# A change to a kernel

A Trainium2 kernel in raw Bass. Each change is traced through the code before it is run; then its result is given, and at the end why.

## The inputs

The reference program's inputs, by name, type and shape:

~~~text
L0_attn_x: float32 [4, 2048, 512]
L0_attn_ln_g: float32 [512]
L0_attn_ln_b: float32 [512]
L0_attn_W_qkv: float32 [512, 1536]
L0_attn_b_qkv: float32 [1536]
L0_attn_W_gate: float32 [512, 512]
L0_attn_b_gate: float32 [512]
L0_attn_W_proj: float32 [512, 512]
L0_attn_b_proj: float32 [512]
L0_ffn_U1: float32 [512, 128]
L0_ffn_V1: float32 [128, 2048]
L0_ffn_b1: float32 [2048]
L0_ffn_U2: float32 [2048, 128]
L0_ffn_V2: float32 [128, 512]
L0_ffn_b2: float32 [512]
~~~

## The kernel

This version passes the check below. Parts that the changes do not touch are left out, as marked.

~~~python
import concourse.bass as bass
from concourse import mybir
from contextlib import ExitStack
F32 = mybir.dt.float32
F32R = mybir.dt.float32r
ALU = mybir.AluOpType
ACT = mybir.ActivationFunctionType
AX = mybir.AxisListType
P = 128
BATCHES = 4
SEQ = 2048
DM = 512
HEAD = 32
DFF = 2048
RANK = 128
KT = DM // P
HPG = P // HEAD
FT = DFF // P
PAIRS = FT // 2
CHUNKS = BATCHES * SEQ // P
POSITIONS = SEQ // P
GROUP = 2 * P
GROUPS = CHUNKS // 2
EPS = 1e-5
NH = DM // HEAD
class Chunk:
    def __init__(self, p, off):
        self.p, self.off = p, off
        self.slot = off % 4
        self.half = off % 2
        m = 4 * p + off if isinstance(p, int) else None
        self.exists = m is None or 0 <= m < CHUNKS
        self.first = m is not None and m < BATCHES
        self.row = (p + off // 4) * P
    def done(self, per=1, i=1):
        return self.p * (4 * per) + (per * self.off + i)
    def dmas(self):
        return self.p * 16 + 16 * (self.off // 4 + 1)
class Group:
    def __init__(self, p, off):
        self.p, self.off = p, off
        g = 2 * p + off if isinstance(p, int) else None
        self.exists = g is None or 0 <= g < GROUPS
    def done(self, per=1, i=1):
        return self.p * (2 * per) + (per * self.off + i)
    def chunk(self, a):
        return Chunk(self.p, 2 * self.off + a)
def wait(eng, sem, value):
    if isinstance(value, int) and value <= 0:
        return
    eng.wait_ge(sem, value)
def is_last(p):
    return isinstance(p, int) and p == POSITIONS
def steps(step):
    for p in range(POSITIONS + 1):
        for b in range(BATCHES):
            step(p, b)
def block_kernel(nc, x, ln_g, ln_b, w_qkv, b_qkv, w_gate, b_gate, w_proj, b_proj,
                 u1, v1, b1, u2, v2, b2, out, carry_dram):
    ctx = ExitStack()
    with ctx:
        def sb(name, shape, dt=F32):
            return ctx.enter_context(nc.sbuf_tensor(name, shape, dt))
        def sb_over(name, over, shape, dt):
            with nc.sbuf_tensor(name, shape, F32) as first:
                pass
            return first, sb(over, shape, dt)
        def sem(name):
            return ctx.enter_context(nc.semaphore(name))
# ... lines 70 to 75 left out
        GATE, KEY, QUERY, VALUE = range(4)
        bias = sb("bias", [P, 4, DM])
# ... lines 78 to 86 left out
        x1s = sb("x1s", [P, 4, DM])
        zs = sb("zs", [P, DM])
        gate = sb("gate", [P, DM])
        keys = sb("keys", [P, 2, DM])
        values = sb("values", [P, 2, DM])
        queries = sb("queries", [P, DM])
# ... lines 93 to 102 left out
        query_t, key_t = sb("query_t", [P, KT, P]), sb("key_t", [P, KT, P])
        ot_hi, ot_lo = sb("ot_hi", [P, KT, P], F32R), sb("ot_lo", [P, KT, P], F32R)
        state_bd = sb("state_bd", [P, 4, KT, P])
        probs = sb("probs", [P, HPG, KT * P])
# ... lines 107 to 109 left out
        h_hi = sb("h_hi", [P, 2, 2 * GROUP], F32R)
        h_full, h_lo = sb_over("h_full", "h_lo", [P, 2, 2 * GROUP], F32R)
        lnb_wide = probs[:, 0, :].rearrange("p (k n) -> p k n", k=KT)
        def bank(name):
            return ctx.enter_context(nc.psum_tensor(name, [P, DM], F32))
        ps_a = bank("ps_a")
        ps_b = bank("ps_b")
        ps_t = bank("ps_t")
        ps_c = bank("ps_c")
        ps_d = bank("ps_d")
        ps_h = [bank("ps_h0"), bank("ps_h1")]
        ps_q = bank("ps_q")
        ps_scores = [ps_c, ps_d, ps_t, ps_a]
        names = """vectors_turned cols_ready stage_hi stage_lo stage_bias consts_pool state_zero
            biases late_biases vectors wide bias_ready
            x_stats x_small z_ready xb_ready tz_done zt_hi_ready zt_ready
            gate_done gate_evac gate_sig gate_scale_ready
            key_done key_steps key_ready key_hi_ready key_lo_ready
            query_done query_steps value_done value_ready
            sums_done den_steps tk_done key_t_ready tq_done query_t_ready
            scores_done probs_ready state_done state_ready ot_done ot_hi_ready ot_ready
            y_done x1_steps x1_small z1_ready x1b_ready tx_done x1t_hi_ready x1t_ready
            p_done pt_hi_ready pt_ready h_done h_full_ready h_hi_ready h_lo_ready
            qacc_done qt_hi_ready qt_ready result_done result_ready carry_in""".split()
        s = {n: sem(n) for n in names}
        x_in = [sem(f"x_in{i}") for i in range(4)]
        stored = [sem(f"stored{i}") for i in range(4)]
        carry_out = [sem(f"carry_out{i}") for i in range(4)]
        stage_in = [sem(f"stage_in{i}") for i in range(6)]
        wq_v = w_qkv.rearrange("(k p) n -> k p n", p=P)
        wg_v = w_gate.rearrange("(k p) n -> k p n", p=P)
        tiles = [(wg_v[k, :, :], wx_hi[:, k, GATE, :], wx_lo[:, k, GATE, :], None, None) for k in range(KT)]
        for group, third in ((KEY, 1), (QUERY, 0), (VALUE, 2)):
            tiles += [(wq_v[k, :, third * DM:(third + 1) * DM], wx_hi[:, k, group, :],
                       wx_lo[:, k, group, :], k, group) for k in range(KT)]
        wp_v = w_proj.rearrange("(k p) n -> k p n", p=P)
        tiles += [(wp_v[k, :, :], wp_hi[:, k, :], wp_lo[:, k, :], None, None) for k in range(KT)]
        flat = "p k n -> p (k n)"
        tiles.append((u1.rearrange("(k p) n -> p k n", p=P), u1_hi[:, :, :].rearrange(flat),
                      u1_lo[:, :, :].rearrange(flat), None, None))
        for i in range(FT // 4):
            four = slice(4 * i, 4 * i + 4)
            tiles.append((v1[:, i * DM:(i + 1) * DM], v1_hi[:, four, :].rearrange(flat),
                          v1_lo[:, four, :].rearrange(flat), None, None))
        for i in range(FT // 4):
            four = slice(4 * i, 4 * i + 4)
            tiles.append((u2[i * DM:(i + 1) * DM, :].rearrange("(k p) n -> p k n", p=P),
                          u2_hi[:, four, :].rearrange(flat), u2_lo[:, four, :].rearrange(flat), None, None))
        tiles.append((v2, v2_hi[:, :], v2_lo[:, :], None, None))
        FIRST = 4 * KT
        early_tiles = range(FIRST, FIRST + 3)
        late_tiles = [range(FIRST + 3, FIRST + 9), range(FIRST + 9, FIRST + 12), range(FIRST + 12, len(tiles))]
        def stage(t):
            i = t % 6
            return x1s[:, i, :] if i < 4 else h_full[:, i - 4, :]
        with_bias = [t for t, tile in enumerate(tiles) if tile[4] is not None]
        bias_order = [KEY, QUERY, VALUE]
        bias_banks = [ps_c, ps_d, ps_h[0]]
        block = ctx.enter_context(nc.Block())
        @block.sync
        def _(sp):
            def load_x(c):
                if not c.exists:
                    return
                wait(sp, s["x1_steps"], Chunk(c.p, c.off - 4).done(3, 1))
                sp.dma_start(xs[:, c.slot, :], x[c.slot, bass.ds(c.row, P), :]).then_inc(x_in[c.slot], 16)
            def store(c):
                sp.wait_ge(s["result_ready"], c.done())
                sp.dma_start(out[c.slot, bass.ds(c.row, P), :], x1s[:, c.slot, :]).then_inc(stored[c.slot], 16)
            at = 0
            for v, k in ((b1, FT), (ln_g, KT), (ln_b, KT)):
                sp.dma_start(vector_rows[at:at + k, :], v.rearrange("(k p) -> k p", p=P))\
                    .then_inc(s["vectors"], 16)
                at += k
            def load_tiles(ts):
                for t in ts:
                    src, slot = tiles[t][0], stage(t)
                    if t >= 6:
                        sp.wait_ge(s["stage_lo"], t - 5)
                        used = sum(w <= t - 6 for w in with_bias)
                        if used:
                            sp.wait_ge(s["stage_bias"], used)
                    dst = slot if len(src.shape) == 2 else slot.rearrange("p (k n) -> p k n", k=src.shape[1])
                    sp.dma_start(dst, src).then_inc(stage_in[t % 6], 16)
            load_x(Chunk(0, 0))
            load_tiles(range(8))
            load_x(Chunk(0, 1))
            load_tiles(range(8, FIRST))
            load_x(Chunk(0, 2))
            load_tiles(range(FIRST, FIRST + 6))
            def step(p, b):
                if isinstance(p, int) and 4 * p + b < 2:
                    load_tiles((range(FIRST + 6, FIRST + 9), range(FIRST + 9, len(tiles)))[b])
                if b % 2:
                    g = Group(p, (b - 5) // 2)
                    for a in range(2):
                        if g.exists:
                            store(g.chunk(a))
                c = Chunk(p, b)
                if c.exists:
                    sp.wait_ge(s["den_steps"], c.done(6, 2))
                    sp.dma_start(carry_dram[c.slot:c.slot + 1, :], key_sums[P - 1:P, :])\
                        .then_inc(carry_out[c.slot], 16)
                after = Chunk(p, b + 1)
                if after.exists and not after.first:
                    sp.wait_ge(carry_out[c.slot], c.dmas())
                    sp.dma_start(key_sums[:, :], carry_dram[after.slot:after.slot + 1, :].broadcast_to([P, DM]))\
                        .then_inc(s["carry_in"], 16)
                load_x(Chunk(p, b + 3))
            steps(step)
            for i in range(4):
                sp.wait_ge(stored[i], 16 * POSITIONS)
                sp.wait_ge(carry_out[i], 16 * POSITIONS)
        @block.gpsimd
        def _(pool):
            E = nc.gpsimd
            E.memset(causal, 1.0).then_inc(s["consts_pool"], 1)
            E.memset(ident[:, :], 0.0).then_inc(s["consts_pool"], 1)
            E.memset(minus_half[:, :], -0.5).then_inc(s["consts_pool"], 1)
            E.memset(eps_col[:, :], EPS).then_inc(s["consts_pool"], 1)
            E.memset(probs[:, 0, :], 1.0).then_inc(s["consts_pool"], 1)
            pool.wait_ge(s["consts_pool"], 5)
            E.affine_select(out=causal_r[:, :], in_=causal, compare_op=ALU.is_ge, fill=0.0, base=0,
                            pattern=[[1, P]], channel_multiplier=-1).then_inc(s["consts_pool"], 1)
            E.affine_select(out=ident[:, :], in_=ident[:, :], compare_op=ALU.not_equal, fill=1.0, base=0,
                            pattern=[[-1, P]], channel_multiplier=1).then_inc(s["consts_pool"], 1)
            pool.wait_ge(s["cols_ready"], 1)
            for k in range(KT):
                E.tensor_scalar(lnb_wide[:, k, :], lnb_wide[:, k, :], lnb_cols[:, k:k + 1], 0.0,
                                ALU.mult, ALU.add).then_inc(s["wide"], 1)
            def tiny(out_, a, b, op, sem_):
                E.tensor_tensor(out_, a, b, op).then_inc(sem_, 1)
# ... lines 242 to 258 left out
            def add_bias(c):
                if c.exists:
                    pool.wait_ge(s["z_ready"], c.done())
                    E.tensor_tensor(xs[:, c.slot, :], xs[:, c.slot, :], bias_proj[:, :], ALU.add)\
                        .then_inc(s["xb_ready"], 1)
            pool.wait_ge(s["consts_pool"], 7)
            small_stats(Chunk(0, 0))
            small_stats(Chunk(0, 1))
            pool.wait_ge(s["late_biases"], 16 * 2)
            add_bias(Chunk(0, 0))
            def h_tail(g, i):
                pool.wait_ge(s["h_hi_ready"], g.done(PAIRS, i + 1))
                E.tensor_tensor(h_lo[:, i % 2, :], h_full[:, i % 2, :], h_hi[:, i % 2, :].bitcast(F32),
                                ALU.subtract).then_inc(s["h_lo_ready"], 1)
            def step(p, b):
                n, c, d = Chunk(p, b), Chunk(p, b - 1), Chunk(p, b - 2)
                ffn = Group(p, (b - 3) // 2) if b % 2 else Group(p, (b - 4) // 2)
                pairs = range(4) if b % 2 else range(4, 8)
                if d.exists:
                    pool.wait_ge(s["z1_ready"], d.done())
                    E.tensor_tensor(x1s[:, d.slot, :], x1s[:, d.slot, :], bias_out[:, :], ALU.add)\
                        .then_inc(s["x1b_ready"], 1)
                if ffn.exists and b % 2 == 0 and not is_last(p):
                    h_tail(ffn, pairs[0])
                if n.exists:
                    eps_wide = eps_col[:, :].broadcast_to([P, DM])
                    pool.wait_ge(s["key_steps"], n.done(3, 3))
                    E.tensor_tensor(keys[:, n.half, :], keys[:, n.half, :], eps_wide, ALU.add)\
                        .then_inc(s["key_ready"], 1)
                if ffn.exists and not is_last(p):
                    if b % 2:
                        h_tail(ffn, pairs[0])
                    h_tail(ffn, pairs[1])
                add_bias(Chunk(p, b + 1))
                if n.exists:
                    pool.wait_ge(s["key_hi_ready"], n.done())
                    E.tensor_tensor(key_lo[:, :], keys[:, n.half, :], key_hi[:, :].bitcast(F32),
                                    ALU.subtract).then_inc(s["key_lo_ready"], 1)
                if ffn.exists and not is_last(p):
                    h_tail(ffn, pairs[2])
                    h_tail(ffn, pairs[3])
                if c.exists:
                    pool.wait_ge(s["x1_steps"], c.done(3, 3))
                    wait(pool, s["z1_ready"], d.done())
                    tiny(small1[:, 0:1], moments1[:, 1:2], eps_col[:, :], ALU.add, s["x1_small"])
                    pool.wait_ge(s["x1_small"], c.done(2, 1))
                    tiny(small1[:, 1:2], small1[:, 0:1], minus_half[:, :], ALU.pow, s["x1_small"])
                small_stats(Chunk(p, b + 2))
            steps(step)
        @block.scalar
        def _(act):
            E = nc.scalar
            act.dma_start(bias[:, GATE, :], b_gate.rearrange("(a n) -> a n", a=1).broadcast_to([P, DM]))\
                .then_inc(s["biases"], 16)
            act.wait_ge(s["vectors_turned"], 1)
            E.activation(cols[:, :], ps_q[:, 0:FT + 2 * KT], ACT.Copy).then_inc(s["cols_ready"], 1)
            act.wait_ge(s["cols_ready"], 1)
            def z_head(c):
                if c.exists:
                    act.wait_ge(s["tz_done"], c.done())
                    E.activation(zt_hi[:, :, :].rearrange(flat), ps_t[:, :], ACT.Copy)\
                        .then_inc(s["zt_hi_ready"], 1)
            def tile_heads(ts):
                for t in ts:
                    _, hi, _, k, _ = tiles[t]
                    act.wait_ge(stage_in[t % 6], 16 * (t // 6 + 1))
                    scale = 1.0 if k is None else g_cols[:, k:k + 1]
                    E.activation(hi, stage(t), ACT.Copy, scale=scale).then_inc(s["stage_hi"], 1)
            tile_heads(range(KT))
            z_head(Chunk(0, 0))
            tile_heads(range(KT, 6))
            b_row = b_qkv.rearrange("(a n) -> a n", a=1)
            for group, third in ((KEY, 1), (QUERY, 0), (VALUE, 2)):
                act.dma_start(bias[:, group, :], b_row[:, third * DM:(third + 1) * DM].broadcast_to([P, DM]))\
                    .then_inc(s["biases"], 16)
            tile_heads(range(6, FIRST))
            act.dma_start(bias_proj[:, :], b_proj.rearrange("(a n) -> a n", a=1).broadcast_to([P, DM]))\
                .then_inc(s["late_biases"], 16)
            act.dma_start(bias_out[:, :], b2.rearrange("(a n) -> a n", a=1).broadcast_to([P, DM]))\
                .then_inc(s["late_biases"], 16)
            def gelu(g, i):
                act.wait_ge(s["h_done"], g.done(PAIRS, i + 1))
                for a in range(2):
                    last = E.activation(h_full[:, i % 2, a * GROUP:(a + 1) * GROUP],
                                        ps_h[i % 2][:, a * GROUP:(a + 1) * GROUP], ACT.Gelu_apprx_tanh,
                                        bias=b1_cols[:, 2 * i + a:2 * i + a + 1])
                last.then_inc(s["h_full_ready"], 1)
            def step(p, b):
                n, c, d = Chunk(p, b), Chunk(p, b - 1), Chunk(p, b - 2)
                ffn = Group(p, (b - 3) // 2) if b % 2 else Group(p, (b - 4) // 2)
                pairs = range(4) if b % 2 else range(4, 8)
                if c.exists:
                    act.wait_ge(s["tq_done"], c.done())
                    E.activation(query_t[:, :, :].rearrange(flat), ps_t[:, :], ACT.Copy)\
                        .then_inc(s["query_t_ready"], 1)
                if n.exists:
                    act.wait_ge(s["gate_evac"], n.done())
                    E.activation(gate[:, :], gate[:, :], ACT.Sigmoid, accum_out=gate_sum[:, :])\
                        .then_inc(s["gate_sig"], 1)
                if isinstance(p, int) and 4 * p + b == 0:
                    tile_heads(early_tiles)
                if d.exists:
                    act.wait_ge(s["tx_done"], d.done())
                    E.activation(x1t_hi[:, :, d.half * P:(d.half + 1) * P],
                                 ps_t[:, :].rearrange("p (k n) -> p k n", k=KT), ACT.Copy)\
                        .then_inc(s["x1t_hi_ready"], 1)
                if c.exists:
                    act.wait_ge(s["tk_done"], c.done())
                    E.activation(key_t[:, :, :].rearrange(flat), ps_t[:, :], ACT.Copy)\
                        .then_inc(s["key_t_ready"], 1)
                if b % 2 and ffn.exists:
                    act.wait_ge(s["p_done"], ffn.done())
                    E.activation(pt_hi[:, :], ps_c[:, 0:GROUP], ACT.Copy).then_inc(s["pt_hi_ready"], 1)
                if ffn.exists and b % 2 == 0:
                    gelu(ffn, pairs[0])
                if ffn.exists and b % 2:
                    gelu(ffn, pairs[0])
                if ffn.exists:
                    gelu(ffn, pairs[1])
                if n.exists:
                    act.wait_ge(s["key_ready"], n.done())
                    E.activation(key_hi[:, :], keys[:, n.half, :], ACT.Copy).then_inc(s["key_hi_ready"], 1)
                if ffn.exists:
                    gelu(ffn, pairs[2])
                if c.exists:
                    act.wait_ge(s["ot_done"], c.done())
                    E.activation(ot_hi[:, :, :].rearrange(flat), ps_b[:, :], ACT.Copy)\
                        .then_inc(s["ot_hi_ready"], 1)
                z_head(Chunk(p, b + 1))
                if ffn.exists:
                    gelu(ffn, pairs[3])
                    if b % 2 == 0:
                        act.wait_ge(s["qacc_done"], ffn.done())
                        E.activation(qt_hi[:, :], ps_q[:, 0:GROUP], ACT.Copy).then_inc(s["qt_hi_ready"], 1)
                if isinstance(p, int) and 4 * p + b < 3:
                    tile_heads(late_tiles[b])
            steps(step)
        @block.vector
        def _(dve):
            E = nc.vector
            def x_stats_wait(c):
                if c.exists:
                    dve.wait_ge(x_in[c.slot], c.dmas())
                    wait(dve, s["x_small"], Chunk(c.p, c.off - 4).done(6, 6))
            def x_stats(c):
                if c.exists:
                    E.bn_stats(stats[:, c.slot, :], xs[:, c.slot, :]).then_inc(s["x_stats"], 1)
            def x_moments(c):
                if c.exists:
                    E.bn_aggr(moments[:, c.slot, :], stats[:, c.slot, :]).then_inc(s["x_stats"], 1)
            def x_norm(c):
                if c.exists:
                    dve.wait_ge(s["x_small"], c.done(6, 2))
                    before = Chunk(c.p, c.off - 3)
                    if before.exists:
                        dve.wait_ge(s["tx_done"], before.done())
                    E.tensor_scalar(zs[:, :], xs[:, c.slot, :], moments[:, c.slot, 0:1], small[:, c.slot, 1:2],
                                    ALU.subtract, ALU.mult).then_inc(s["z_ready"], 1)
            E.memset(state_bd[:, :, :, :].rearrange("p b k n -> p (b k n)"), 0.0).then_inc(s["state_zero"], 1)
            def first_stats(m):
                x_stats_wait(Chunk(0, m))
                x_stats(Chunk(0, m))
                dve.wait_ge(s["x_stats"], 2 * m + 1)
                x_moments(Chunk(0, m))
            first_stats(0)
            x_norm(Chunk(0, 0))
            dve.wait_ge(s["cols_ready"], 1)
            def z_tail(c):
                if c.exists:
                    dve.wait_ge(s["zt_hi_ready"], c.done())
                    E.tensor_tensor(zt_lo[:, :, :].rearrange(flat), ps_t[:, :],
                                    zt_hi[:, :, :].rearrange(flat).bitcast(F32), ALU.subtract)\
                        .then_inc(s["zt_ready"], 1)
            def tile_tails(ts):
                for t in ts:
                    _, hi, lo, k, _ = tiles[t]
                    dve.wait_ge(s["stage_hi"], t + 1)
                    if k is None:
                        E.tensor_tensor(lo, stage(t), hi.bitcast(F32), ALU.subtract)\
                            .then_inc(s["stage_lo"], 1)
                    else:
                        E.scalar_tensor_tensor(out=lo, in0=stage(t), scalar=g_cols[:, k:k + 1],
                                               in1=hi.bitcast(F32), op0=ALU.mult, op1=ALU.subtract)\
                            .then_inc(s["stage_lo"], 1)
            tile_tails(range(KT))
            z_tail(Chunk(0, 0))
            tile_tails(range(KT, 10))
            first_stats(1)
            tile_tails(range(10, FIRST))
            dve.wait_ge(s["biases"], 16 * 4)
            for i, group in enumerate(bias_order):
                dve.wait_ge(s["stage_bias"], KT * (i + 1))
                ps = bias_banks[i]
                E.tensor_tensor(bias[:, group, :], ps[:, :], bias[:, group, :], ALU.add)\
                    .then_inc(s["bias_ready"], 1)
            dve.wait_ge(s["bias_ready"], 3)
            def squared_relu(n, done, chain, ps, group, dst, between=lambda: None):
                dve.wait_ge(done, n.done())
                E.scalar_tensor_tensor(out=dst, in0=ps[:, :], scalar=small[:, n.slot, 4:5],
                                       in1=bias[:, group, :], op0=ALU.mult, op1=ALU.add).then_inc(chain, 1)
                dve.wait_ge(chain, n.done(3, 1))
                E.scalar_tensor_tensor(out=dst, in0=dst, scalar=gate_scale[:, 1:2], in1=gate[:, :],
                                       op0=ALU.mult, op1=ALU.mult).then_inc(chain, 1)
                between()
                dve.wait_ge(chain, n.done(3, 2))
                E.scalar_tensor_tensor(out=dst, in0=dst, scalar=0.0, in1=dst, op0=ALU.max, op1=ALU.mult)\
                    .then_inc(chain, 1)
            def h_head(g, i, tail=False):
                dve.wait_ge(s["h_full_ready"], g.done(PAIRS, i + 1))
                E.tensor_copy(h_hi[:, i % 2, :], h_full[:, i % 2, :]).then_inc(s["h_hi_ready"], 1)
                if tail:
                    dve.wait_ge(s["h_hi_ready"], g.done(PAIRS, i + 1))
                    dve.wait_ge(s["h_lo_ready"], g.done(PAIRS, i))
                    E.tensor_tensor(h_lo[:, i % 2, :], h_full[:, i % 2, :], h_hi[:, i % 2, :].bitcast(F32),
                                    ALU.subtract).then_inc(s["h_lo_ready"], 1)
            def step(p, b):
                n, c, d = Chunk(p, b), Chunk(p, b - 1), Chunk(p, b - 2)
                ffn = Group(p, (b - 3) // 2) if b % 2 else Group(p, (b - 4) // 2)
                pairs = range(4) if b % 2 else range(4, 8)
                finishing = is_last(p)
                def x1t_tail():
                    if d.exists:
                        dve.wait_ge(s["x1t_hi_ready"], d.done())
                        part = slice(d.half * P, (d.half + 1) * P)
                        E.tensor_tensor(x1t_lo[:, :, part], ps_t[:, :].rearrange("p (k n) -> p k n", k=KT),
                                        x1t_hi[:, :, part].bitcast(F32), ALU.subtract).then_inc(s["x1t_ready"], 1)
                if n.exists:
                    dve.wait_ge(s["gate_done"], n.done())
                    E.tensor_tensor(gate[:, :], ps_b[:, :], bias[:, GATE, :], ALU.add)\
                        .then_inc(s["gate_evac"], 1)
                    dve.wait_ge(s["gate_sig"], n.done())
                    E.tensor_scalar(gate_scale[:, 0:1], gate_sum[:, :], 1.0 / DM, EPS, ALU.mult, ALU.add)\
                        .then_inc(s["gate_scale_ready"], 1)
                    dve.wait_ge(s["gate_scale_ready"], n.done(2, 1))
                    E.reciprocal(gate_scale[:, 1:2], gate_scale[:, 0:1]).then_inc(s["gate_scale_ready"], 1)
                    dve.wait_ge(s["gate_scale_ready"], n.done(2, 2))
                    dve.wait_ge(s["x_small"], n.done(6, 6))
                    squared_relu(n, s["key_done"], s["key_steps"], ps_a, KEY, keys[:, n.half, :],
                                 x1t_tail)
                else:
                    x1t_tail()
                if b % 2:
                    g = Group(p, (b - 5) // 2)
                    for a in range(2):
                        if g.exists:
                            r = g.chunk(a)
                            ps = (ps_c, ps_d)[a]
                            dve.wait_ge(s["result_done"], g.done(2, a + 1))
                            dve.wait_ge(s["x1b_ready"], r.done())
                            E.tensor_tensor(x1s[:, r.slot, :], ps[:, :], x1s[:, r.slot, :], ALU.add)\
                                .then_inc(s["result_ready"], 1)
                if n.exists:
                    if c.exists:
                        dve.wait_ge(s["tq_done"], c.done())
                    squared_relu(n, s["query_done"], s["query_steps"], ps_b, QUERY, queries[:, :])
                x_norm(Chunk(p, b + 1))
                if b % 2 and ffn.exists:
                    dve.wait_ge(s["pt_hi_ready"], ffn.done())
                    E.tensor_tensor(pt_lo[:, :], ps_c[:, 0:GROUP], pt_hi[:, :].bitcast(F32), ALU.subtract)\
                        .then_inc(s["pt_ready"], 1)
                if ffn.exists and b % 2 == 0:
                    h_head(ffn, pairs[0], finishing)
                if n.exists:
                    dve.wait_ge(s["value_done"], n.done())
                    E.scalar_tensor_tensor(out=values[:, n.half, :], in0=ps_a[:, :],
                                           scalar=small[:, n.slot, 4:5], in1=bias[:, VALUE, :],
                                           op0=ALU.mult, op1=ALU.add).then_inc(s["value_ready"], 1)
                if isinstance(p, int) and 4 * p + b == 0:
                    tile_tails(early_tiles)
                if ffn.exists:
                    if b % 2:
                        h_head(ffn, pairs[0], finishing)
                    h_head(ffn, pairs[1], finishing)
                if c.exists:
                    dve.wait_ge(s["scores_done"], c.done())
                    for j in range(HPG):
                        E.tensor_tensor(probs[:, j, :].rearrange("p (k t) -> p k t", k=KT),
                                        ps_scores[j][:, :].rearrange("p (k t) -> p k t", k=KT),
                                        causal.unsqueeze(1).broadcast_to([P, KT, P]), ALU.mult)\
# ... lines 538 to 556 left out
                if n.exists:
# ... lines 558 to 563 left out
                    else:
                        dve.wait_ge(s["carry_in"], Chunk(n.p, n.off - 4).done(16, 16))
                        E.tensor_tensor(key_sums[:, :], ps_b[:, :], key_sums[:, :], ALU.add).then_inc(den_steps, 1)
                    dve.wait_ge(den_steps, n.done(6, 1))
                    dve.wait_ge(s["query_steps"], n.done(3, 3))
                    E.scalar_tensor_tensor(out=gate[:, :], in0=queries[:, :], scalar=EPS, in1=key_sums[:, :],
                                           op0=ALU.add, op1=ALU.mult).then_inc(den_steps, 1)
                    dve.wait_ge(den_steps, n.done(6, 2))
                    E.tensor_reduce(den[:, 0, :], gate[:, :].rearrange("p (h d) -> p h d", d=HEAD), AX.X,
                                    ALU.add).then_inc(den_steps, 1)
                    dve.wait_ge(den_steps, n.done(6, 3))
                    E.tensor_scalar(den[:, 1, :], den[:, 0, :], EPS, None, ALU.add).then_inc(den_steps, 1)
                    dve.wait_ge(den_steps, n.done(6, 4))
                    E.reciprocal(den[:, 2, :], den[:, 1, :]).then_inc(den_steps, 1)
                    dve.wait_ge(den_steps, n.done(6, 5))
                    by_head = queries[:, :].rearrange("p (h d) -> p h d", d=HEAD)
                    E.scalar_tensor_tensor(out=by_head, in0=by_head, scalar=EPS,
                                           in1=den[:, 2, :].unsqueeze(2).broadcast_to([P, NH, HEAD]),
                                           op0=ALU.add, op1=ALU.mult).then_inc(den_steps, 1)
                if c.exists:
                    dve.wait_ge(s["y_done"], c.done())
                    dve.wait_ge(s["xb_ready"], c.done())
                    before = Chunk(c.p, c.off - 4)
                    if before.exists:
                        dve.wait_ge(stored[c.slot], before.dmas())
                    E.tensor_tensor(x1s[:, c.slot, :], ps_a[:, :], xs[:, c.slot, :], ALU.add)\
                        .then_inc(s["x1_steps"], 1)
                    dve.wait_ge(s["x1_steps"], c.done(3, 1))
                    E.bn_stats(stats1[:, :], x1s[:, c.slot, :]).then_inc(s["x1_steps"], 1)
                    dve.wait_ge(s["x1_steps"], c.done(3, 2))
                    wait(dve, s["x1_small"], d.done(2, 2))
# ... lines 595 to 619 left out
        def _(pe):
            E = nc.tensor
            def product(ps, weights, moving, start=True, stop=True):
                last = len(weights) - 1
                for i, ((wh, wl), (mh, ml)) in enumerate(zip(weights, moving)):
                    E.matmul(ps, wh, mh, start=start and i == 0, stop=False)
                    E.matmul(ps, wh, ml, start=False, stop=False)
                    mm = E.matmul(ps, wl, mh, start=False, stop=stop and i == last)
                return mm
            def transpose4(src, done):
                for k in range(KT):
                    mm = E.transpose(ps_t[:, k * P:(k + 1) * P], src[:, k * P:(k + 1) * P], ident[:, :])
                mm.then_inc(done, 1)
            def project(group, ps, done):
                product(ps[:, :], [(zt_hi[:, k, :], zt_lo[:, k, :]) for k in range(KT)],
                        [(wx_hi[:, k, group, :], wx_lo[:, k, group, :]) for k in range(KT)]).then_inc(done, 1)
            pe.wait_ge(s["vectors"], 48)
            pe.wait_ge(s["consts_pool"], 7)
            rows = FT + 2 * KT
            E.transpose(ps_q[:, 0:rows], vector_rows, ident[0:rows, 0:rows]).then_inc(s["vectors_turned"], 1)
            def bias_products(i):
                if i == 0:
                    pe.wait_ge(s["wide"], KT)
                for t in with_bias[KT * i:KT * (i + 1)]:
                    k = tiles[t][3]
                    pe.wait_ge(stage_in[t % 6], 16 * (t // 6 + 1))
                    E.matmul(bias_banks[i][:, :], lnb_wide[:, k, :], stage(t), start=k == 0, stop=k == KT - 1)\
                        .then_inc(s["stage_bias"], 1)
            def tz(c):
                if not c.exists:
                    return
                pe.wait_ge(s["z_ready"], c.done())
                before = Chunk(c.p, c.off - 2)
                if before.exists:
                    pe.wait_ge(s["probs_ready"], before.done(HPG, HPG))
                transpose4(zs, s["tz_done"])
            tz(Chunk(0, 0))
            bias_products(0)
            def h_pair(g, i):
                if i == 0:
                    pe.wait_ge(s["pt_ready"], g.done())
                if i >= 2:
                    pe.wait_ge(s["h_full_ready"], g.done(PAIRS, i - 1))
                else:
                    wait(pe, s["h_full_ready"], Group(g.p, g.off - 1).done(PAIRS, PAIRS - 1 + i))
                for a in range(2):
                    j = 2 * i + a
                    mm = product(ps_h[i % 2][:, a * GROUP:(a + 1) * GROUP], [(v1_hi[:, j, :], v1_lo[:, j, :])],
                                 [(pt_hi[:, :], pt_lo[:, :])])
                mm.then_inc(s["h_done"], 1)
            def q_pair(g, i):
                pe.wait_ge(s["h_lo_ready"], g.done(PAIRS, i + 1))
                if i == 0:
                    wait(pe, s["qt_ready"], Group(g.p, g.off - 1).done())
                cols = [slice(a * GROUP, (a + 1) * GROUP) for a in range(2)]
                mm = product(ps_q[:, 0:GROUP], [(u2_hi[:, 2 * i + a, :], u2_lo[:, 2 * i + a, :]) for a in range(2)],
                             [(h_hi[:, i % 2, q], h_lo[:, i % 2, q]) for q in cols],
                             start=i == 0, stop=i == PAIRS - 1)
                if i == PAIRS - 1:
                    mm.then_inc(s["qacc_done"], 1)
            def step(p, b):
                n, c, d = Chunk(p, b), Chunk(p, b - 1), Chunk(p, b - 2)
                ffn = Group(p, (b - 3) // 2) if b % 2 else Group(p, (b - 4) // 2)
                result = Group(p, (b - 5) // 2) if b % 2 else None
                pairs = range(4) if b % 2 else range(4, 8)
                if n.exists:
                    pe.wait_ge(s["zt_ready"], n.done())
                    if c.exists:
                        pe.wait_ge(s["den_steps"], c.done(6, 1))
                    else:
                        bias_products(1)
                        pe.wait_ge(s["stage_lo"], KT)
                    project(GATE, ps_b, s["gate_done"])
                    if not c.exists:
                        bias_products(2)
                        pe.wait_ge(s["stage_lo"], 2 * KT)
                if c.exists:
                    pe.wait_ge(s["den_steps"], c.done(6, 6))
                    if n.exists:
                        pe.wait_ge(s["zt_ready"], n.done())
                    else:
                        pe.wait_ge(s["probs_ready"], d.done(HPG, HPG))
                    transpose4(queries, s["tq_done"])
                if n.exists:
                    if d.exists:
                        pe.wait_ge(s["x1_steps"], d.done(3, 1))
                    project(KEY, ps_a, s["key_done"])
                    if not c.exists:
                        pe.wait_ge(s["stage_lo"], FIRST)
                if d.exists:
                    pe.wait_ge(s["z1_ready"], d.done())
                    if c.exists:
                        pe.wait_ge(s["query_t_ready"], c.done())
                    else:
                        pe.wait_ge(s["probs_ready"], d.done(HPG, HPG))
                    transpose4(zs, s["tx_done"])
                if result is not None and result.exists:
                    pe.wait_ge(s["qt_ready"], result.done())
                    for a in range(2):
                        cols = slice(a * P, (a + 1) * P)
                        ps = (ps_c, ps_d)[a]
                        before = d if d.exists else Chunk(0, CHUNKS - 1)
                        if a:
                            pe.wait_ge(s["probs_ready"], before.done(HPG, 2))
                        else:
                            pe.wait_ge(s["state_ready"], before.done())
                        product(ps[:, :], [(qt_hi[:, cols], qt_lo[:, cols])], [(v2_hi[:, :], v2_lo[:, :])])\
                            .then_inc(s["result_done"], 1)
# ... lines 728 to 730 left out
                if c.exists:
# ... lines 732 to 735 left out
                    pe.wait_ge(s["key_ready"], c.done())
                    transpose4(keys[:, c.half, :], s["tk_done"])
                if b % 2 and ffn.exists:
                    if isinstance(p, int) and p == 0:
                        pe.wait_ge(s["stage_lo"], len(tiles))
                    pe.wait_ge(s["x1t_ready"], d.done())
                    pe.wait_ge(s["state_ready"], d.done())
                    if result.exists:
                        pe.wait_ge(s["result_ready"], result.chunk(0).done())
                    product(ps_c[:, 0:GROUP], [(u1_hi[:, k, :], u1_lo[:, k, :]) for k in range(KT)],
                            [(x1t_hi[:, k, :], x1t_lo[:, k, :]) for k in range(KT)]).then_inc(s["p_done"], 1)
                if ffn.exists and b % 2 == 0:
                    h_pair(ffn, pairs[0])
                if n.exists:
                    pe.wait_ge(s["key_steps"], n.done(3, 1))
                    project(VALUE, ps_a, s["value_done"])
                if ffn.exists and b % 2:
                    h_pair(ffn, pairs[0])
                if ffn.exists:
                    h_pair(ffn, pairs[1])
                if c.exists:
                    if n.exists:
                        pe.wait_ge(s["query_steps"], n.done(3, 1))
                    else:
                        pe.wait_ge(s["den_steps"], c.done(6, 1))
                    if not c.first:
                        pe.wait_ge(s["state_ready"], Chunk(c.p, c.off - 4).done())
                    if not c.first:
# ... lines 764 to 771 left out
                    if d.exists:
                        pe.wait_ge(s["state_ready"], d.done())
                        pe.wait_ge(s["probs_ready"], d.done(HPG, HPG))
                    if n.exists:
                        pe.wait_ge(s["value_ready"], n.done())
# ... lines 777 to 788 left out
                if c.exists:
                    pe.wait_ge(s["value_ready"], c.done())
                    pe.wait_ge(s["probs_ready"], c.done(HPG, 1))
                    for ft in range(KT):
                        cols = slice(ft * P, (ft + 1) * P)
# ... lines 794 to 798 left out
                if c.exists:
                    pe.wait_ge(s["probs_ready"], c.done(HPG, HPG))
                    for ft in range(KT):
                        for j in range(HPG):
# ... lines 803 to 820 left out
                if c.exists:
                    if c.first:
                        pe.wait_ge(s["stage_lo"], FIRST + KT)
                    pe.wait_ge(s["ot_ready"], c.done())
                    if n.exists:
# ... lines 826 to 833 left out
_INS = ['L0_attn_x', 'L0_attn_ln_g', 'L0_attn_ln_b', 'L0_attn_W_qkv', 'L0_attn_b_qkv', 'L0_attn_W_gate',
        'L0_attn_b_gate', 'L0_attn_W_proj', 'L0_attn_b_proj', 'L0_ffn_U1', 'L0_ffn_V1', 'L0_ffn_b1',
        'L0_ffn_U2', 'L0_ffn_V2', 'L0_ffn_b2']
def kernel(**inputs):
# ... lines 838 to 843 left out
    for name in _INS:
        a = _np.ascontiguousarray(inputs[name])
        arrays[name] = a
        args.append(nc.dram_tensor(name, a.shape, _mybir.dt.from_np(a.dtype), kind="ExternalInput").ap())
    out = nc.dram_tensor("out", (BATCHES, SEQ, DM), _mybir.dt.float32, kind="ExternalOutput").ap()
    carry_dram = nc.dram_tensor("carry_rows", (BATCHES, DM), _mybir.dt.float32, kind="Internal").ap()
# ... lines 850 to 853 left out
~~~

## The check

Each version is built for the chip and then run in the instruction-level simulator with its race detector on. The run must end, and the outputs must be finite and agree with the reference within bounds. A version can fail by a data race, a semaphore race, a deadlock, NaN or inf, wrong values, a read of memory that it has not written, or a refusal by the build. The simulator fills memory that was never written with NaN and refuses most reads of bytes that still belong to an earlier tile. The race detector takes semaphore waits and drains, with what follows from them, as order. Queue order serves between TensorE's matmuls and transposes, except in the row-tile case below; on another engine it does not order a compute instruction's write after an earlier compute instruction's read, whatever the distance. It also counts as data races, when nothing orders them, two engines on one PSUM bank and 32-partition quadrant, reads included; two matmuls from different row tiles of one tiling mode into one bank and quadrant; and two Pool instructions in which different Q7 cores both read or both write the same 16 partitions, the cores being counted from each operand's start partition. A wait on an engine's compute instruction covers its earlier compute instructions. Most reads of SBUF or PSUM bytes last written under another tensor's name are refused, padding included.

## Change 1, to the kernel above

~~~diff
--- before.py
+++ after.py
@@ -120,7 +120,7 @@
         ps_h = [bank("ps_h0"), bank("ps_h1")]
         ps_q = bank("ps_q")
         ps_scores = [ps_c, ps_d, ps_t, ps_a]
-        names = """vectors_turned cols_ready stage_hi stage_lo stage_bias consts_pool state_zero
+        names = """gate_bias vectors_turned cols_ready stage_hi stage_lo stage_bias consts_pool state_zero
             biases late_biases vectors wide bias_ready
             x_stats x_small z_ready xb_ready tz_done zt_hi_ready zt_ready
             gate_done gate_evac gate_sig gate_scale_ready
@@ -135,7 +135,7 @@
         x_in = [sem(f"x_in{i}") for i in range(4)]
         stored = [sem(f"stored{i}") for i in range(4)]
         carry_out = [sem(f"carry_out{i}") for i in range(4)]
-        stage_in = [sem(f"stage_in{i}") for i in range(6)]
+        stage_in = [sem(f"stage_in{i}") for i in range(4 * KT)]
         wq_v = w_qkv.rearrange("(k p) n -> k p n", p=P)
         wg_v = w_gate.rearrange("(k p) n -> k p n", p=P)
         tiles = [(wg_v[k, :, :], wx_hi[:, k, GATE, :], wx_lo[:, k, GATE, :], None, None) for k in range(KT)]
@@ -159,9 +159,17 @@
         FIRST = 4 * KT
         early_tiles = range(FIRST, FIRST + 3)
         late_tiles = [range(FIRST + 3, FIRST + 9), range(FIRST + 9, FIRST + 12), range(FIRST + 12, len(tiles))]
+        RING = 6
+        stages = [x1s[:, i, :] for i in range(4)] + [h_full[:, i, :] for i in range(2)]
+        stages += [probs[:, i, :] for i in range(1, HPG)] + [keys[:, i, :] for i in range(2)]
+        stages += [values[:, i, :] for i in range(2)] + [queries[:, :]]
+        stages += [t_[:, :, :].rearrange(flat) for t_ in (query_t, key_t)]
+        def stage_of(t):
+            return t if t < FIRST else (t - FIRST) % RING
         def stage(t):
-            i = t % 6
-            return x1s[:, i, :] if i < 4 else h_full[:, i - 4, :]
+            return stages[stage_of(t)]
+        def tile_landed(eng, t):
+            eng.wait_ge(stage_in[stage_of(t)], 16 if t < FIRST else 16 * ((t - FIRST) // RING + 2))
         with_bias = [t for t, tile in enumerate(tiles) if tile[4] is not None]
         bias_order = [KEY, QUERY, VALUE]
         bias_banks = [ps_c, ps_d, ps_h[0]]
@@ -184,17 +192,18 @@
             def load_tiles(ts):
                 for t in ts:
                     src, slot = tiles[t][0], stage(t)
-                    if t >= 6:
-                        sp.wait_ge(s["stage_lo"], t - 5)
-                        used = sum(w <= t - 6 for w in with_bias)
+                    if t >= FIRST:
+                        before = max(t - FIRST if t < FIRST + RING else t - RING, 0)
+                        sp.wait_ge(s["stage_lo"], before + 1)
+                        used = sum(w <= before for w in with_bias)
                         if used:
                             sp.wait_ge(s["stage_bias"], used)
                     dst = slot if len(src.shape) == 2 else slot.rearrange("p (k n) -> p k n", k=src.shape[1])
-                    sp.dma_start(dst, src).then_inc(stage_in[t % 6], 16)
+                    sp.dma_start(dst, src).then_inc(stage_in[stage_of(t)], 16)
             load_x(Chunk(0, 0))
-            load_tiles(range(8))
+            load_tiles(range(2 * KT))
             load_x(Chunk(0, 1))
-            load_tiles(range(8, FIRST))
+            load_tiles(range(2 * KT, FIRST))
             load_x(Chunk(0, 2))
             load_tiles(range(FIRST, FIRST + 6))
             def step(p, b):
@@ -309,7 +318,7 @@
         def _(act):
             E = nc.scalar
             act.dma_start(bias[:, GATE, :], b_gate.rearrange("(a n) -> a n", a=1).broadcast_to([P, DM]))\
-                .then_inc(s["biases"], 16)
+                .then_inc(s["gate_bias"], 16)
             act.wait_ge(s["vectors_turned"], 1)
             E.activation(cols[:, :], ps_q[:, 0:FT + 2 * KT], ACT.Copy).then_inc(s["cols_ready"], 1)
             act.wait_ge(s["cols_ready"], 1)
@@ -321,17 +330,17 @@
             def tile_heads(ts):
                 for t in ts:
                     _, hi, _, k, _ = tiles[t]
-                    act.wait_ge(stage_in[t % 6], 16 * (t // 6 + 1))
+                    tile_landed(act, t)
                     scale = 1.0 if k is None else g_cols[:, k:k + 1]
                     E.activation(hi, stage(t), ACT.Copy, scale=scale).then_inc(s["stage_hi"], 1)
             tile_heads(range(KT))
             z_head(Chunk(0, 0))
-            tile_heads(range(KT, 6))
+            tile_heads(range(KT, 2 * KT))
             b_row = b_qkv.rearrange("(a n) -> a n", a=1)
             for group, third in ((KEY, 1), (QUERY, 0), (VALUE, 2)):
                 act.dma_start(bias[:, group, :], b_row[:, third * DM:(third + 1) * DM].broadcast_to([P, DM]))\
                     .then_inc(s["biases"], 16)
-            tile_heads(range(6, FIRST))
+            tile_heads(range(2 * KT, FIRST))
             act.dma_start(bias_proj[:, :], b_proj.rearrange("(a n) -> a n", a=1).broadcast_to([P, DM]))\
                 .then_inc(s["late_biases"], 16)
             act.dma_start(bias_out[:, :], b2.rearrange("(a n) -> a n", a=1).broadcast_to([P, DM]))\
@@ -445,13 +454,12 @@
             tile_tails(range(KT, 10))
             first_stats(1)
             tile_tails(range(10, FIRST))
-            dve.wait_ge(s["biases"], 16 * 4)
-            for i, group in enumerate(bias_order):
+            def add_rows(i):
+                dve.wait_ge(s["biases"], 16 * 3)
                 dve.wait_ge(s["stage_bias"], KT * (i + 1))
-                ps = bias_banks[i]
-                E.tensor_tensor(bias[:, group, :], ps[:, :], bias[:, group, :], ALU.add)\
-                    .then_inc(s["bias_ready"], 1)
-            dve.wait_ge(s["bias_ready"], 3)
+                mine = bias[:, bias_order[i], :]
+                E.tensor_tensor(mine, bias_banks[i][:, :], mine, ALU.add).then_inc(s["bias_ready"], 1)
+                dve.wait_ge(s["bias_ready"], i + 1)
             def squared_relu(n, done, chain, ps, group, dst, between=lambda: None):
                 dve.wait_ge(done, n.done())
                 E.scalar_tensor_tensor(out=dst, in0=ps[:, :], scalar=small[:, n.slot, 4:5],
@@ -484,6 +492,8 @@
                                         x1t_hi[:, :, part].bitcast(F32), ALU.subtract).then_inc(s["x1t_ready"], 1)
                 if n.exists:
                     dve.wait_ge(s["gate_done"], n.done())
+                    if not c.exists:
+                        dve.wait_ge(s["gate_bias"], 16)
                     E.tensor_tensor(gate[:, :], ps_b[:, :], bias[:, GATE, :], ALU.add)\
                         .then_inc(s["gate_evac"], 1)
                     dve.wait_ge(s["gate_sig"], n.done())
@@ -493,6 +503,8 @@
                     E.reciprocal(gate_scale[:, 1:2], gate_scale[:, 0:1]).then_inc(s["gate_scale_ready"], 1)
                     dve.wait_ge(s["gate_scale_ready"], n.done(2, 2))
                     dve.wait_ge(s["x_small"], n.done(6, 6))
+                    if not c.exists:
+                        add_rows(0)
                     squared_relu(n, s["key_done"], s["key_steps"], ps_a, KEY, keys[:, n.half, :],
                                  x1t_tail)
                 else:
@@ -510,6 +522,8 @@
                 if n.exists:
                     if c.exists:
                         dve.wait_ge(s["tq_done"], c.done())
+                    else:
+                        add_rows(1)
                     squared_relu(n, s["query_done"], s["query_steps"], ps_b, QUERY, queries[:, :])
                 x_norm(Chunk(p, b + 1))
                 if b % 2 and ffn.exists:
@@ -519,6 +533,8 @@
                 if ffn.exists and b % 2 == 0:
                     h_head(ffn, pairs[0], finishing)
                 if n.exists:
+                    if not c.exists:
+                        add_rows(2)
                     dve.wait_ge(s["value_done"], n.done())
                     E.scalar_tensor_tensor(out=values[:, n.half, :], in0=ps_a[:, :],
                                            scalar=small[:, n.slot, 4:5], in1=bias[:, VALUE, :],
@@ -642,7 +658,7 @@
                     pe.wait_ge(s["wide"], KT)
                 for t in with_bias[KT * i:KT * (i + 1)]:
                     k = tiles[t][3]
-                    pe.wait_ge(stage_in[t % 6], 16 * (t // 6 + 1))
+                    tile_landed(pe, t)
                     E.matmul(bias_banks[i][:, :], lnb_wide[:, k, :], stage(t), start=k == 0, stop=k == KT - 1)\
                         .then_inc(s["stage_bias"], 1)
             def tz(c):
@@ -654,7 +670,6 @@
                     pe.wait_ge(s["probs_ready"], before.done(HPG, HPG))
                 transpose4(zs, s["tz_done"])
             tz(Chunk(0, 0))
-            bias_products(0)
             def h_pair(g, i):
                 if i == 0:
                     pe.wait_ge(s["pt_ready"], g.done())
@@ -687,11 +702,10 @@
                     if c.exists:
                         pe.wait_ge(s["den_steps"], c.done(6, 1))
                     else:
-                        bias_products(1)
                         pe.wait_ge(s["stage_lo"], KT)
                     project(GATE, ps_b, s["gate_done"])
                     if not c.exists:
-                        bias_products(2)
+                        bias_products(0)
                         pe.wait_ge(s["stage_lo"], 2 * KT)
                 if c.exists:
                     pe.wait_ge(s["den_steps"], c.done(6, 6))
@@ -705,7 +719,8 @@
                         pe.wait_ge(s["x1_steps"], d.done(3, 1))
                     project(KEY, ps_a, s["key_done"])
                     if not c.exists:
-                        pe.wait_ge(s["stage_lo"], FIRST)
+                        bias_products(1)
+                        pe.wait_ge(s["stage_lo"], 3 * KT)
                 if d.exists:
                     pe.wait_ge(s["z1_ready"], d.done())
                     if c.exists:
@@ -747,6 +762,9 @@
                 if ffn.exists and b % 2 == 0:
                     h_pair(ffn, pairs[0])
                 if n.exists:
+                    if not c.exists:
+                        bias_products(2)
+                        pe.wait_ge(s["stage_lo"], FIRST)
                     pe.wait_ge(s["key_steps"], n.done(3, 1))
                     project(VALUE, ps_a, s["value_done"])
                 if ffn.exists and b % 2:
~~~

### Trace

1. The diff, hunk by hunk.
 - Names: new semaphore `gate_bias`; `stage_in` grows from 6 to 16.
 - `stages`: a list over x1s, h_full, probs[1..3], keys, values, queries, query_t and key_t; `stage_of`, `stage` and `tile_landed` use it.
 - SP `load_tiles`: tiles 0 to 15 load with no wait; from 16 on, waits use `before`. Ranges are rewritten.
 - ACT: the gate bias DMA increments `gate_bias`; head ranges are regrouped.
 - DVE: `add_rows(i)` replaces the loop over three bias groups; it is called inside step (0,0), with a `gate_bias` wait.
 - PE: `bias_products(0)`, `(1)` and `(2)` move behind GATE, behind KEY and in front of VALUE; `stage_lo` thresholds change.

2. Slot map. The list has 4 + 2 + 3 + 2 + 2 + 1 + 2 = 16 entries, which equals `4 * KT`. Slots 0-3 are x1s, 4-5 h_full, 6-8 probs[1], [2], [3], 9 keys[0], 10 keys[1], 11 values[0], 12 values[1], 13 queries, 14 query_t and 15 key_t. Every entry is [128, 512] fp32. `lnb_wide` sits in probs[0], which is not staged, so the bias products' weights are not overwritten by a load. Each slot is written by its DMA under its own name before it is read.

3. Semaphore total: 67 names + 4 + 4 + 4 + 16 = 95. The Trainium skill's overview gives 256 per core, so this fits.

4. Landing counts. Tile 0 waits for 16 on slot 0; tile 16 for 16 * (0 + 2) = 32; tile 22 for 16 * (6 // 6 + 2) = 48. Slot 0 receives exactly those DMAs in that order. Could tile 20 raise `stage_in[4]` while PE waits on tile 4? Its `before` is 4, so it waits for `stage_lo` 5 and `used` = 1, thus `stage_bias` 1, which follows PE's read of tile 4. Tile 21 has `before` 5 and waits for `stage_bias` 2. For tile 22, `before` is 16, `stage_lo` 17 and `used` 12. All are consistent, and no two DMAs overlap on one of these semaphores.

5. Deadlock in the start? SP issues tiles 0 to 15 without a wait. At tile 20 it blocks until PE runs `bias_products(0)`. PE needs `stage_lo` 4 for GATE and then landed tiles 4 to 7 and `wide` 4; none needs tile 20. DVE runs `tile_tails` through 15, which needs ACT heads 0 to 15, all landed. DVE's `add_rows(0)` needs `biases` 48, from three DMAs that ACT issues before its step, and `stage_bias` 4, produced after GATE. `add_rows(1)` needs 8, produced after KEY. `add_rows(2)` needs 12, produced before PE's `key_steps` wait in the VALUE block. The printed waits form no cycle. Part of PE's step is left out (the lines before the key transposes), so the QUERY projection is not seen.

6. `gate_bias`: one DMA, one wait for 16, placed before the first read of `bias[:, GATE, :]`. `biases` now collects three DMAs and the wait is for the full 48. The Trainium skill's DMA page says that only a full count proves that all data landed, and this waits for the sum of all three. It closes.

7. PSUM. `bias_products(0)` writes ps_c, (1) ps_d, (2) ps_h[0]. Each `add_rows(i)` waits for `stage_bias` 4, 8, 12, at which point the bank's fourth matmul is complete and the next group goes to another bank. A PSUM source and an SBUF source suit VectorE. No conflict there.

8. Reuse of the new slots. Old staging used only x1s and h_full, which are first written late. Now keys[0] is slot 9. `with_bias` is 4 to 15, so `bias_products(1)` takes `with_bias[4:8]` = 8, 9, 10, 11. It reads `stage(9)` = `keys[:, 0, :]` as the moving operand. When does chunk 0 first write that buffer? `squared_relu(n, s["key_done"], ..., keys[:, n.half, :], x1t_tail)` with `n.half` = 0 writes keys[0] after `dve.wait_ge(done, n.done())`, which is `key_done` >= 1.

9. Who orders that write after the matmul read? PE's order is `project(KEY, ps_a, s["key_done"])`, then `bias_products(1)`. `key_done` is raised by the last KEY matmul, before the matmul on tile 9. DVE's waits in step (0,0) before the write are: `gate_done` 1, `gate_bias` 16, `gate_sig` 1, `gate_scale_ready` 1 and 2, `x_small` 6, `biases` 48, `stage_bias` 4, `bias_ready` 1, `key_done` 1. `stage_bias` 4 covers tiles 4 to 7 only. The matmul on tile 9 raises it to 6. `add_rows(1)`, which waits for 8, comes after the three KEY instructions. Could another engine carry the order? `gate_sig` comes from ACT, whose tile heads wait on DMAs only; `x_small` comes from Pool's statistics, small_stats, partly left out, but no wait printed ahead of it on Pool is for KEY or anything that PE issues behind it. PE's KEY itself waits on nothing from a later point. Nothing orders the DVE write and the PE read.

10. DVE's own earlier read of slot 9 in `tile_tails`: is its write-after-read ordered? `gate_evac` is raised after it, ACT waits for that and raises `gate_sig`, and DVE waits for `gate_sig`. That part is ordered, so only the PE read is open.

11. The same question for queries, slot 13. `bias_products(2)` reads tiles 12 to 15 and stands just before VALUE. DVE writes `queries[:, :]` once `query_done` is reached and `stage_bias` 8 is met by `add_rows(1)`; the matmul on tile 13 raises it to 10. DVE reaches the third count only in `add_rows(2)`, after the query chain. On the printed lines this pair is open too. values[0] (tile 11) is written after `stage_bias` 12, so it closes.

12. Weighing. Counts, space, banks and the startup chain hold. The fault met first is keys[0]: DVE's first KEY result overwrites a staged QUERY weight tile that PE has yet to read or is reading, with no wait between. The detector should see this on every schedule. Wrong bias rows could follow, yet the unordered pair is met earlier. The forecast is a data race.

Verdict before the run: it fails with a data race (chance of passing: 4 in 100).

### Result

The version failed with a data race.

~~~text
RaceCondition: Single-core race (core 0)
WRITE(keys) without proper synchronization with prior op READ(keys) which is PE instruction #35, but this WRITE is only synchronized with PE instructions through #33.
Prior Instruction I-10358 :  PE Matmult wait:S[stage_in9]>=16 out=[dt.float32@ps_d_set:[[512, 128], [1, 512]]] in=[dt.float32@keys_set:[[1024, 128], [1, 512]], dt.float32@probs_set+128:[[2048, 128], [1, 128]]] start_tensor_calc=False stop_tensor_calc=False tile_size=(128, 128) tile_position=(0, 0)  update:S[stage_bias]++1
Current Instruction I-4708 : DVE TensorScalarPtr wait:S[key_done]>=1 out=[dt.float32@keys_set:[[1024, 128], [1, 512]]] in=[dt.float32@ps_a_set:[[512, 128], [1, 512]], dt.float32@small_set+4:[[24, 128], [1, 1]], dt.float32@bias_set+512:[[2048, 128], [1, 512]]] op0=AluOpType.mult reverse0=False op1=AluOpType.add reverse1=False apply_transpose=False is_tensor_scalar_addr=False is_scalar_tensor_tensor=True is_tensor_tensor_scan=False negate_second_output=False  update:S[key_steps]++1
~~~

## Trying a fix

Steps 8 and 9 found it: the matmul on `stage_in9`, PE #35, reads `keys`; DVE's `key_done` write is synchronized only through #33. Step 11's `queries` has the same slip. Both buffers need tiles covered by `stage_bias` 4. Tiles 28 and 29 also entered x1s[0] and x1s[1], formerly h_full.

~~~diff
--- before.py
+++ after.py
@@ -161,7 +161,7 @@
         late_tiles = [range(FIRST + 3, FIRST + 9), range(FIRST + 9, FIRST + 12), range(FIRST + 12, len(tiles))]
         RING = 6
-        stages = [x1s[:, i, :] for i in range(4)] + [h_full[:, i, :] for i in range(2)]
-        stages += [probs[:, i, :] for i in range(1, HPG)] + [keys[:, i, :] for i in range(2)]
-        stages += [values[:, i, :] for i in range(2)] + [queries[:, :]]
+        stages = [h_full[:, i, :] for i in range(2)] + [x1s[:, i, :] for i in range(4)]
+        stages += [keys[:, 0, :], queries[:, :]] + [probs[:, i, :] for i in range(1, HPG)]
+        stages += [keys[:, 1, :]] + [values[:, i, :] for i in range(2)]
         stages += [t_[:, :, :].rearrange(flat) for t_ in (query_t, key_t)]
         def stage_of(t):
~~~

Tiles 6 and 7 now occupy keys[0] and queries; `add_rows(0)` waits for their matmuls before either write. values[0] holds tile 12, covered by `stage_bias` 12. With h_full first, tiles 16 to 29 regain their old buffers, so 28 cannot overwrite chunk 0's x1s[0]. The list still has 16 entries and the landing counts stand. Left-out aliases and waits remain the risk; a pass is expected. Chance of passing: 88 in 100.

The patched version passed the check.

The run agrees with the startup order and counts; the patched version was not run on a chip. The patch cures the `keys` and `queries` races by moving tiles and adds no wait; the change's overlap stays. The one pass did not test the h_full reorder alone, so that part of the patch is not proven. "Both buffers need tiles covered by `stage_bias` 4" is false for queries: `add_rows(1)` waits for 8 before its write.

## Why change 1 failed

The check's rule decides: a write needs a semaphore order after another engine's read, and a done semaphore raised before that read gives none. Before the change, keys and queries held no staged tile, so `key_done` and `query_done` were enough.

The code shows a second fault, which the failing run did not reach. A staging buffer must be out of the ring by the time its own data goes in. The old `t % 6` put tile 24 last in x1s[0] and tiles 28 and 29 in h_full. The change's `(t - FIRST) % RING`, with x1s first in the list, sent tile 28 to x1s[0] behind `stage_lo` 23, and no printed wait keeps it apart from chunk 0's result there.

The Trainium skill's architecture overview calls unsynchronized concurrent access a real hazard. On a chip DVE could overwrite QUERY weights before PE reads them, which would spoil the QUERY bias row (not run).

The trace in hindsight. The forecast was right, by the real cause. Step 9 decided it, and step 10 rightly set DVE's own read aside. One detail of step 4 is false: slot 0 does not receive exactly the three DMAs that it lists. There are 30 tiles, and tile 28 also goes to slot 0, with a wait for 64. Its count fits the same formula, but the omission hid the second fault: step 12 lets the counts hold without asking whether x1s[0] is still free for tile 28.

Step 11's second open pair stands on the printed lines. The run stopped before it could report it. The patched version lacks it, since queries is tile 7 there.

Steps 5 and 9 touch left-out lines (the QUERY projection and part of small_stats); the verdict did not rest on them. The patched version's pass supports the startup order in the simulator, though with another slot map.

To carry over. When working buffers are lent as staging and their reads are moved later, check for each buffer that its first real write is ordered after every engine's last staged read, by a wait for the count that read raises or for one raised in order after it, or, for the writing engine's own read, by such a wait or an explicit drain. A done semaphore raised before that read on the same engine does not cover it. When the slot formula changes, map the last tiles too, since they may land in a buffer that is already in use.
